# A change to a kernel

A Trainium2 kernel in raw Bass. Each change is traced through the code before it is run; then its result is given, and at the end why.

## The inputs

From the reference program:

~~~python
kernel_name = 'mk_adj_preln_d1_adj_r2_b0ef6a'
_drawn_inputs = setup_inputs
def setup_inputs(seed: int=0):
    np.random.seed(seed)
    _w = jnp.asarray
    def _rec_inputs():
        import jax
        import jax.numpy as jnp
        _gk = jax.random.key(seed)
        x = 7.22e-05 + 1 * jax.random.normal(jax.random.fold_in(_gk, 1), (8, 1024, 512), jnp.float32)
        _a = jax.random.bernoulli(jax.random.fold_in(_gk, 2), 0.0078125, (8, 1024, 1024))
        _a = jnp.logical_or(_a, jnp.swapaxes(_a, -1, -2))
        _a = jnp.logical_or(_a, jnp.eye(1024, dtype=bool))
        _af = _a.astype(jnp.float32)
        _af = _af * jax.random.uniform(jax.random.fold_in(_gk, 3), (8, 1024, 1024), jnp.float32, 0.05, 4.42607)
        adj = _af
        return (x, adj)
    x, adj = _rec_inputs()
    def _L0_gnn_setup():
        import jax, jax.numpy as jnp
        import numpy as np
        NUM_HEADS = 16
        key = jax.random.key(seed)
        ks = jax.random.split(key, 7)
        B, N, D = (16, 256, 512)
        return {'x': jax.random.normal(ks[0], (B, N, D), dtype=jnp.float32), 'spatial_encoding': jax.random.normal(ks[1], (B, N, N), dtype=jnp.float32), 'edge_encoding': jax.random.normal(ks[2], (B, N, N), dtype=jnp.float32), 'Wq': jax.random.normal(ks[3], (D, D), dtype=jnp.float32) * D ** (-0.5), 'Wk': jax.random.normal(ks[4], (D, D), dtype=jnp.float32) * D ** (-0.5), 'Wv': jax.random.normal(ks[5], (D, D), dtype=jnp.float32) * D ** (-0.5), 'Wo': jax.random.normal(ks[6], (D, D), dtype=jnp.float32) * D ** (-0.5)}
    _L0_gnn_all = _L0_gnn_setup()
    _L0_gnn_in = {k: v for k, v in _L0_gnn_all.items() if k in ('Wq', 'Wk', 'Wv', 'Wo')}
    del _L0_gnn_all
    return {'x': x, 'adj': adj, 'L0_gnn_Wq': _L0_gnn_in['Wq'], 'L0_gnn_Wk': _L0_gnn_in['Wk'], 'L0_gnn_Wv': _L0_gnn_in['Wv'], 'L0_gnn_Wo': _L0_gnn_in['Wo']}
def setup_inputs(seed=0):
    import zlib
    import numpy as np
    out = dict(_drawn_inputs(seed))
    spreads = {}
    factors = {'L0_gnn_Wq': 3.005, 'L0_gnn_Wk': 2.957}
    for name, (base, spread) in spreads.items():
        noise = np.random.default_rng([zlib.crc32(name.encode()), seed]).standard_normal(out[name].shape)
        drawn = base * np.exp(spread * noise) if base else spread * noise
        out[name] = jnp.asarray(drawn.astype(out[name].dtype))
    for name, factor in factors.items():
        out[name] = (out[name] * factor).astype(out[name].dtype)
    return out
~~~

## The kernel

This version passes the check below. Parts that the changes do not touch are left out, as marked.

~~~python
from contextlib import ExitStack
import concourse.bass as bass
from concourse import mybir
F32 = mybir.dt.float32
F32R = mybir.dt.float32r
ALU = mybir.AluOpType
ACT = mybir.ActivationFunctionType
P = 128
B, N, D = 8, 1024, 512
H = 16
HD = D // H
J = P // HD
G = H // J
T = N // P
KC = D // P
SLOTS = T * 8
BSLOTS = G * SLOTS
STEPS = G * T * J
EPS = 1e-5
SCALE = D ** -0.5
BIG = 3.0e38
T_LAG = 10
PV_LAG = 12
DVE_BLOCKS = (0, 3, 6)
TAIL = PV_LAG + 5
def plan():
    def four(s):
        return s, s + 1, s + 2, s + 3
    def two(s):
        return s, s, s + 1, s + 1
    parts = []
# ... lines 32 to 48 left out
        for unit, slots in sorted(where.items(), key=lambda kv: kv[1][0]):
# ... lines 50 to 52 left out
PLAN = plan()
def exists(g, unit, first, last):
    if first and g == 0 and (unit[0] == "o" or unit in (("rT", 1), ("rB", 1))):
        return False
    if first and g == 0 and unit == ("q", 1):
        return False
    return not (last and g == G - 1 and (unit == ("q", 0) or unit[0] in ("hT", "k", "vT", "v")))
def ranks(first, last):
    order = [(g, u) for _, g, u, p, _ in PLAN if p == 0 and exists(g, u, first, last)]
    return {x: n for n, x in enumerate(order)}
RANK = {(f, la): ranks(f, la) for f in (False, True) for la in (False, True)}
NORM_AT = [tuple(2 * SLOTS + 17 + 8 * t + n for n in (0, 1, 3)) for t in range(4)] + [
    tuple((G - 1) * SLOTS + 13 + 2 * (t - 4) + n for n in (0, 1, 4)) for t in range(4, T)]
INVERT_STEPS = 5
UNITS = len(RANK[False, False])
FIRST_UNITS = len(RANK[True, False])
HEAD = ([("hT", t) for t in range(4)] + [("k", 0)] + [("hT", t) for t in range(4, T)]
        + [("k", 1), ("q", 0), ("q", 1), ("vT", 0), ("v", 0), ("vT", 1), ("v", 1)])
SPLIT_AT = {0: "k", HEAD.index(("k", 0)): "q", HEAD.index(("q", 1)): "v"}
HEAD_UNITS = len(HEAD)
W_ORDER = "kvq"
FIRST_ORDER = "kqv"
SPLIT = ("hT", "k", "q")
HEAD_SPLITS = sum(u[0] in SPLIT for u in HEAD)
SPLITS = [x for x in RANK[False, False] if x[1][0] in SPLIT]
LACK = UNITS - FIRST_UNITS
def fed(b, g, unit):
    if unit == ("q", 1):
        return b, g
    return (b, g + 1) if g + 1 < G else (b + 1, 0)
def adj_gnn(nc, x, adj, wq, wk, wv, wo, ident_in, pick_in, out):
    with ExitStack() as ctx:
        def sb(name, shape, dt=F32):
            return ctx.enter_context(nc.sbuf_tensor(name, shape, dt))
        def psum(name, shape):
            return ctx.enter_context(nc.psum_tensor(name, shape, F32))
        def sem(name):
            return ctx.enter_context(nc.semaphore(name))
        ident = sb("ident", [P, P])
        pick = sb("pick", [32, 4, P], F32R)
        half = sb("half", [P, 1])
        w_part = sb("w_part", [P, 2, 2, KC, P], F32R)
        wo_sb = sb("wo_sb", [P, KC, D])
        xbuf = sb("xbuf", [P, 4, D])
# ... lines 97 to 100 left out
        hT_hi = sb("hT_hi", [P, KC, N], F32R)
# ... lines 102 to 106 left out
        v_sb = sb("v_sb", [P, 2, T, P])
# ... lines 108 to 113 left out
        rinv_parts = sb("rinv_parts", [P, 32], F32R)
        rT = sb("rT", [32, P], F32R)
        oT = sb("oT", [P, G, N])
        scores = psum("scores", [P, 2, N])
        blockT = psum("blockT", [P, 2, J * P])
        o_acc = psum("o_acc", [P, D])
        side = psum("side", [P, D])
        w_split = {n: nc.dram_tensor(f"w{n}_split", (P, 2, KC, D), F32, kind="Internal").ap() for n in "qkv"}
        def chunks(room):
            return room.rearrange("p a (c o) -> p (a c) o", o=D)
# ... lines 124 to 129 left out
        part = part_hi[:, :], part_lo[:, :]
        first_part = {("k", 0): part, ("q", 1): part,
                      ("q", 0): tuple(probs[:, 1, 0, c * D:(c + 1) * D].bitcast(F32R) for c in range(2)),
                      ("k", 1): tuple(probs[:, 1, 1, c * D:(c + 1) * D].bitcast(F32R) for c in range(2))}
# ... lines 134 to 136 left out
        w_lo_set = sem("w_lo_set")
# ... lines 138 to 151 left out
        side_computed = sem("side_computed")
        hi_split = sem("hi_split")
        side_retired = sem("side_retired")
# ... lines 155 to 168 left out
        def wait(eng, s, value):
            if not isinstance(value, int) or value > 0:
                eng.wait_ge(s, value)
        def wait_apart(eng, s, value):
            wait(eng, s, value)
            if not isinstance(value, int):
                eng.sem_inc(passed, 1)
        def unit_index(b, first, last, g, unit):
            r = RANK[first, last][g, unit]
            if first:
                return HEAD_UNITS + r
            return b * UNITS + (HEAD_UNITS - LACK) + r
        def split_index(b, g, unit):
            return HEAD_SPLITS - 1 + b * len(SPLITS) + SPLITS.index((g, unit))
        def w_slot(g, n):
            return (g * 3 + W_ORDER.index(n) - 3) % 2
        def w_count(b, g, n):
            return (b * (G * 3 // 2) + (g * 3 + W_ORDER.index(n) - 3) // 2 + 1) * 16
        def end_index(n):
            return (B - 1) * UNITS + (HEAD_UNITS - LACK) + len(RANK[False, True]) + n
        def brought(eng, i_tile, mi):
            if mi in DVE_BLOCKS:
                wait(eng, dve_brought, i_tile * len(DVE_BLOCKS) + DVE_BLOCKS.index(mi) + 1)
            else:
                acts = [m for m in range(8) if m not in DVE_BLOCKS]
                wait(eng, act_brought, i_tile * len(acts) + acts.index(mi) + 1)
        def bodies(eng, body, tail):
            body(0, True, False)
            with eng.Fori(1, B - 1) as b:
                body(b, False, False)
            body(B - 1, False, True)
            tail()
        def units_ending(kap, first, last):
            return [(g, u) for s, g, u, _, end in PLAN if s == kap and end and exists(g, u, first, last)]
        @block.sync
        def _(sp):
            def load_x(b, t, after_norm):
                if after_norm:
                    if t >= 4:
                        wait_apart(sp, y_stored[t % 4], (b * 2 + 1) * 16)
                sp.dma_start(xbuf[:, t % 4, :], x[b, t * P:(t + 1) * P, :]).then_inc(x_loaded[t % 4], 16)
            def load_w(g, n):
                slot = w_slot(g, n)
                sp.dma_start(w_part[:, slot].bitcast(F32), w_split[n][:, :, :, g * P:(g + 1) * P]).then_inc(w_loaded[slot], 16)
            def stack_k(buf, c, index, parts=part):
                hi, lo = parts
                wait_apart(sp, side_retired, index + 1)
                for j in range(J):
                    for quad, rows in enumerate((hi, lo, hi, lo)):
                        sp.dma_start(k_stack[quad * HD:(quad + 1) * HD, buf, j, c * D:(c + 1) * D].bitcast(F32),
                                     rows[j * HD:(j + 1) * HD, :].bitcast(F32)).then_inc(k_stacked[c][j], 16)
            def stack_q(c, index, used, parts=part):
                hi, lo = parts
                wait_apart(sp, side_retired, index + 1)
                wait_apart(sp, qk_done, used)
                for j in range(J):
                    for quad, rows in enumerate((hi, hi, lo, lo)):
                        sp.dma_start(q_stack[quad * HD:(quad + 1) * HD, j, c * D:(c + 1) * D].bitcast(F32),
                                     rows[j * HD:(j + 1) * HD, :].bitcast(F32)).then_inc(q_stacked[c][j], 16)
            def keep_w(n):
                i = FIRST_ORDER.index(n)
                for half_of, done in enumerate((w_hi_set, w_lo_set)):
                    wait(sp, done, i + 1)
                    sp.dma_start(w_split[n][:, half_of], w_first[n][half_of].bitcast(F32)).then_inc(w_kept[n], 16)
            def store_y(b, t, index):
                wait_apart(sp, side_retired, index + 1)
                sp.dma_start(out[b, t * P:(t + 1) * P, :], xbuf[:, t % 4, :]).then_inc(y_stored[t % 4], 16)
            sp.dma_start(ident[:, :], ident_in).then_inc(const_loaded, 16)
            for t in range(4):
                load_x(0, t, False)
# ... lines 239 to 242 left out
            for t in range(4, T):
                wait(sp, side_computed, HEAD.index(("hT", t - 4)) + 1)
                load_x(0, t, False)
            stack_k(0, 0, HEAD.index(("k", 0)))
# ... lines 247 to 250 left out
            stack_k(0, 1, HEAD.index(("k", 1)), first_part["k", 1])
            wait(sp, side_computed, HEAD.index(("q", 1)) + 1)
            wait(sp, w_kept["q"], 32)
            stack_q(0, HEAD.index(("q", 0)), 0, first_part["q", 0])
# ... lines 255 to 257 left out
            keep_w("v")
            sp.dma_start(wo_sb[:, :, :], wo.rearrange("(c p) o -> p c o", p=P)).then_inc(wo_loaded, 16)
            wait(sp, w_kept["v"], 32)
            load_w(1, "v")
            wait(sp, side_computed, HEAD.index(("vT", 1)) + 1)
            def body(b, first, last):
                for kap in range(BSLOTS):
                    g, lam = kap // SLOTS, kap % SLOTS
                    for gu, u in units_ending(kap - 1, first, last):
                        index = unit_index(b, first, last, gu, u)
                        bf, gf = fed(b, gu, u)
                        if u in (("k", 1), ("q", 1), ("vT", 1)):
                            nb, ng, nn = bf, gf, {"k": "q", "vT": "k", "q": "v"}[u[0]]
                            if u[0] != "k":
                                nb, ng = (bf, gf + 1) if gf + 1 < G else (bf + 1, 0)
                            if not (last and (ng == 0)):
                                wait_apart(sp, side_computed, index + 1)
                                load_w(ng, nn)
                        if u[0] == "k":
                            stack_k((gu + 1) % 2, u[1], index)
                        if u[0] == "q":
                            stack_q(u[1], index, b * STEPS + gu * T * J + (T * J // 2 if u[1] == 0 else 0))
                        if u[0] == "o":
                            store_y(b - 1, u[1], index)
                            if u[1] < 4:
                                load_x(b - 1, u[1] + 4, True)
                        if u[0] == "hT" and u[1] < 4:
                            wait_apart(sp, side_computed, index + 1)
                            load_x(b + 1, u[1] + 4, False)
                    if g == G - 1 and not last and lam % 8 == 7:
                        t = lam // 8
                        wait_apart(sp, max_done, b * STEPS + (g * T + t) * J + J)
                        sp.dma_start(adj_sb[:, t, :], adj[b + 1, t * P:(t + 1) * P, :]).then_inc(adj_loaded[t], 16)
                    if g == 1 and lam in (10, 12, 14, 16) and not last:
                        t = (lam - 10) // 2
                        if not first:
                            wait_apart(sp, y_stored[t], b * 2 * 16)
                        load_x(b + 1, t, False)
                    if g == G - 1 and lam in (52, 54, 56, 58):
                        t = (lam - 52) // 2
                        if last:
                            wait_apart(sp, y_stored[t], b * 2 * 16)
                        else:
                            wait_apart(sp, side_computed, unit_index(b, first, last, g, ("hT", t + 4)) + 1)
                        load_x(b, t, True)
            def tail():
                for t in range(T):
                    store_y(B - 1, t, end_index(2 + t))
                    if t < 4:
                        load_x(B - 1, t + 4, True)
                for i in range(4):
                    wait_apart(sp, y_stored[i], B * 2 * 16)
            bodies(sp, body, tail)
        @block.tensor
        def _(pe):
            def side_part(b, g, unit, p, end, index, head=False):
                kind, c = unit
                if p == 0:
                    wait(pe, side_retired, index)
                if kind == "hT":
                    wait(pe, normed, b * T + c + 1)
                    for i in range(KC):
                        last = nc.tensor.transpose(side[:, i * P:(i + 1) * P],
                                                   xbuf[:, c % 4, i * P:(i + 1) * P], ident[:, :])
                elif kind in ("k", "q", "vT"):
                    n = kind[0]
                    slot = w_slot(g, n)
                    if head:
                        if p == 0:
                            wait(pe, w_hi_set, FIRST_ORDER.index(n) + 1)
                            wait(pe, w_lo_set, FIRST_ORDER.index(n) + 1)
                        weights = [w_first[n][w][:, p, 0:P] for w in range(2)]
                    else:
                        if p == 0 and unit != ("q", 1):
                            wait(pe, w_loaded[slot], w_count(b, g, n))
                        weights = [w_part[:, slot, w, p, :] for w in range(2)]
                    for i, (w, h) in enumerate(((0, hT_hi), (0, hT_lo), (1, hT_hi))):
                        last = nc.tensor.matmul(side[:, :], weights[w], h[:, p, c * D:(c + 1) * D],
                                                start=p == 0 and i == 0, stop=p == KC - 1 and i == 2)
                elif kind == "v":
                    for i in range(4):
                        last = nc.tensor.transpose(side[:, i * P:(i + 1) * P], v_sb[:, g % 2, c * 4 + i, :],
                                                   ident[:, :])
                elif kind == "rT":
                    wait(pe, r_ready, b * G * 2 + g * 2 + c + 1)
                    last = nc.tensor.transpose(side[0:32, 0:P], rinv_parts[:, :].bitcast(F32), ident[:, :])
                elif kind == "rB":
                    for i in range(4):
                        last = nc.tensor.matmul(side[:, i * P:(i + 1) * P], pick[:, i, :], rT[:, :],
                                                start=True, stop=True)
                elif kind == "o":
                    if p == 0 and c == 0:
                        wait(pe, wo_loaded, 16)
                    last = nc.tensor.matmul(side[:, :], oT[:, p, c * P:(c + 1) * P], wo_sb[:, p, :],
                                            start=p == 0, stop=p == KC - 1)
                if end:
                    last.then_inc(side_computed, 1)
            def transposes(tile, t, mi):
                if mi == 0:
                    wait(pe, exp_done, tile * J + J)
                if mi >= 2:
                    brought(pe, tile, mi - 2)
                else:
                    brought(pe, tile - 1, mi + 6)
                for j in range(J):
                    last = nc.tensor.transpose(blockT[:, mi % 2, j * P:(j + 1) * P],
                                               probs[:, t % 2, j, mi * P:(mi + 1) * P], ident[:, :])
                last.then_inc(block_done, 1)
            def products(tile, half_index, gi, t, mi):
                brought(pe, tile, mi)
                if mi == 0 and t % 4 == 0:
                    wait(pe, o_brought, half_index)
                for j in range(J):
                    last = nc.tensor.matmul(o_acc[j * HD:(j + 1) * HD, (t % 4) * P:(t % 4 + 1) * P],
                                            v_sb[:, gi % 2, mi, j * HD:(j + 1) * HD],
                                            probsT[:, mi % 4, j * P:(j + 1) * P],
                                            start=mi == 0, stop=mi == 7, tile_position=(0, j * HD))
                last.then_inc(pv_done, 1)
            wait(pe, const_loaded, 16)
            for n, unit in enumerate(HEAD):
                for p in range(1 if unit[0] in ("hT", "v") else 4):
                    side_part(0, 0, unit, p, unit[0] in ("hT", "v") or p == 3, n, head=True)
            def body(b, first, last):
                for kap in range(BSLOTS + (TAIL if last else 0)):
                    g, t, mi = kap // SLOTS, kap % SLOTS // 8, kap % 8
                    if kap < BSLOTS and mi % 2 == 0:
                        j = mi // 2
                        s = kap // 2
                        if t == 0:
                            for c in range(2):
                                wait(pe, k_stacked[c][j], (b * G + g + 1) * 16 * 4)
                        if t % 4 == 0:
                            wait(pe, q_stacked[t // 4][j], (b * G + g + 1) * 16 * 4)
                        wait(pe, exp_done, b * STEPS + s - 1)
                        for c in range(2):
                            mm = nc.tensor.matmul(scores[:, s % 2, c * D:(c + 1) * D],
                                                  q_stack[:, j, t * P:(t + 1) * P],
                                                  k_stack[:, g % 2, j, c * D:(c + 1) * D], start=True, stop=True)
                        mm.then_inc(qk_done, 1)
                    i = kap - T_LAG
                    if not (first and i < 0) and i < BSLOTS:
                        transposes(b * G * T + i // 8, i // 8 % T, i % 8)
                    for s, gu, u, p, end in PLAN:
                        if s != kap or not exists(gu, u, first, last):
                            continue
                        if u[0] == "hT":
                            bb, gg = b + 1, 0
                        elif u[0] in ("k", "q", "vT", "v"):
                            bb, gg = fed(b, gu, u)
                        elif u in (("rT", 1), ("rB", 1)):
                            bb, gg = b, gu - 1
                        else:
                            bb, gg = b, gu
                        side_part(bb, gg, u, p, end, unit_index(b, first, last, gu, u))
                    if kap % 2 == PV_LAG % 2:
                        continue
                    for i in (kap - PV_LAG - 1, kap - PV_LAG):
                        if not (first and i < 0) and i < BSLOTS:
                            products(b * G * T + i // 8, b * G * 2 + i // 32, i // SLOTS % G, i // 8 % T, i % 8)
            def tail():
                for n, unit in enumerate([("rT", 1), ("rB", 1)] + [("o", t) for t in range(T)]):
                    for p in range(4 if unit[0] == "o" else 1):
                        side_part(B - 1, G - 1, unit, p, unit[0] != "o" or p == 3, end_index(n))
            wait(pe, pick_set, 1)
            bodies(pe, body, tail)
        @block.scalar
        def _(act):
            def retire(b, g, unit, index, hi=part[0], head=False):
                kind, c = unit
                if kind == "hT":
                    act.wait_ge(side_computed, index + 1)
                    nc.scalar.activation(hT_hi[:, :, c * P:(c + 1) * P],
                                         side[:, :].rearrange("p (i n) -> p i n", i=KC), ACT.Relu
                                         ).then_inc(hi_split, 1)
                elif kind == "vT":
                    act.wait_ge(side_computed, index + 1)
                    nc.scalar.activation(v_sb[:, g % 2, c * 4:(c + 1) * 4, :],
                                         side[:, :].rearrange("p (i n) -> p i n", i=4), ACT.Copy
                                         ).then_inc(side_retired, 1)
                elif kind == "v":
                    act.wait_ge(side_computed, index + 1)
                    nc.scalar.activation(v_sb[:, g % 2, c * 4:(c + 1) * 4, :],
                                         side[:, :].rearrange("p (i n) -> p i n", i=4), ACT.Copy
                                         ).then_inc(side_retired, 1)
                elif kind == "k":
                    act.wait_ge(side_computed, index + 1)
                    if head:
                        wait(act, w_lo_set, c)
                    elif c == 0:
                        stacked(q_stacked[1], b * G + g)
                    else:
                        stacked(k_stacked[0], b * G + g + 1)
                    nc.scalar.activation(hi, side[:, :], ACT.Copy).then_inc(hi_split, 1)
                elif kind == "q":
                    act.wait_ge(side_computed, index + 1)
                    if head:
                        if c == 0:
                            wait(act, w_lo_set, 1)
                        else:
                            stacked(k_stacked[0], 1)
                    else:
                        stacked(k_stacked[1] if c == 0 else q_stacked[0], b * G + g + 1)
                    nc.scalar.activation(hi, side[:, :], ACT.Copy, scale=SCALE / 2).then_inc(hi_split, 1)
            def stacked(parts, count):
                for j in range(J):
                    wait(act, parts[j], count * 16 * 4)
            def bring(tile, mi):
                act.wait_ge(block_done, tile * 8 + mi + 1)
                wait(act, pv_done, tile * 8 + mi - 3)
                nc.scalar.activation(probsT[:, mi % 4, :], blockT[:, mi % 2, :], ACT.Copy).then_inc(act_brought, 1)
            def bring_o(half_index, pv_count, o_used):
                act.wait_ge(pv_done, pv_count)
                wait(act, side_computed, o_used)
                nc.scalar.activation(oT[:, half_index // 2 % G, half_index % 2 * D:(half_index % 2 + 1) * D],
                                     o_acc[:, :], ACT.Copy).then_inc(o_brought, 1)
            def split_w(n):
                wait(act, w_arrived[n], 16)
                if n == "v":
                    wait(act, w_kept["k"], 32)
                nc.scalar.activation(w_first[n][0], w_whole[n], ACT.Copy).then_inc(w_hi_set, 1)
            for n, unit in enumerate(HEAD):
                if n in SPLIT_AT:
                    split_w(SPLIT_AT[n])
                retire(0, 0, unit, n, first_part.get(unit, part)[0], head=True)
            def body(b, first, last):
                for kap in range(BSLOTS + (TAIL if last else 0)):
                    g, t, mi = kap // SLOTS, kap % SLOTS // 8, kap % 8
                    i = kap - T_LAG
                    if i % 8 not in DVE_BLOCKS and not (first and i < 0) and i < BSLOTS:
                        bring(b * G * T + i // 8, i % 8)
                    if kap < BSLOTS and mi % 2 == 1:
                        j, s = mi // 2, kap // 2
                        act.wait_ge(max_done, b * STEPS + s + 1)
                        if j == 0:
                            wait(act, block_done, (b * G * T + g * T + t - 1) * 8)
                        nc.scalar.activation(probs[:, t % 2, j, :], scores[:, s % 2, :], ACT.Exp,
                                             bias=neg_max[:, g % 2, t * J + j:t * J + j + 1], scale=-1.0,
                                             accum_out=row_sum[:, g % 2, t * J + j:t * J + j + 1]
                                             ).then_inc(exp_done, 1)
                    i = kap - PV_LAG
                    if i % 32 == 31 and not (first and i < 0) and i < BSLOTS:
                        hh = i // 32
                        o_used = 0
                        if hh in (0, 1) and not first:
                            o_used = unit_index(b, first, last, 0, ("o", 4 * hh + 3)) + 1
                        bring_o(hh, (b * BSLOTS) + i + 1, o_used)
                    for gu, u in units_ending(kap, first, last):
                        bb, gg = fed(b, gu, u) if u[0] in ("k", "q", "vT", "v") else (b, gu)
                        retire(bb, gg, u, unit_index(b, first, last, gu, u))
            bodies(act, body, lambda: None)
        @block.vector
        def _(dve):
            def norm_stats(b, t):
                slot = t % 4
                wait_apart(dve, moments_done, b * T + t)
                dve.wait_ge(x_loaded[slot], norm_loads(b, t))
                nc.vector.bn_stats(stats[:, :], xbuf[:, slot, :]).then_inc(stats_done, 1)
            def norm_moments(b, t):
                slot = t % 4
                wait_apart(dve, stats_done, b * T + t + 1)
                nc.vector.bn_aggr(moments[:, slot, :], stats[:, :]).then_inc(moments_done, 1)
            def norm_loads(b, t):
                before = 0 if isinstance(b, int) and b == 0 else 4 * b - 2
                return (before + t // 4 + 1) * 16
            def normalise(b, t):
                slot = t % 4
                dve.wait_ge(rstd_done, b * T + t + 1)
                nc.vector.tensor_scalar(xbuf[:, slot, :], xbuf[:, slot, :], moments[:, slot, 0:1],
                                        rstd[:, slot:slot + 1], ALU.subtract, ALU.mult).then_inc(normed, 1)
            def retire(b, g, unit, index, split=0, parts=part):
                kind, c = unit
                if kind in ("k", "q"):
                    dve.wait_ge(hi_split, split + 1)
                    nc.vector.scalar_tensor_tensor(parts[1], side[:, :], 1.0 if kind == "k" else SCALE / 2,
                                                   parts[0].bitcast(F32), ALU.mult, ALU.subtract
                                                   ).then_inc(side_retired, 1)
                elif kind == "hT":
                    dve.wait_ge(hi_split, split + 1)
                    nc.vector.scalar_tensor_tensor(hT_lo[:, :, c * P:(c + 1) * P],
                                                   side[:, :].rearrange("p (i n) -> p i n", i=KC), 0.0,
                                                   hT_hi[:, :, c * P:(c + 1) * P].bitcast(F32),
                                                   ALU.max, ALU.subtract).then_inc(side_retired, 1)
                elif kind == "rT":
                    dve.wait_ge(side_computed, index + 1)
                    nc.vector.tensor_copy(rT[:, :], side[0:32, 0:P]).then_inc(side_retired, 1)
                elif kind == "rB":
                    dve.wait_ge(side_computed, index + 1)
                    dve.wait_ge(o_brought, (b * G + g) * 2 + c + 1)
                    o_half = oT[:, g % G, c * D:(c + 1) * D]
                    nc.vector.tensor_tensor(o_half, side[:, :], o_half, ALU.mult).then_inc(side_retired, 1)
                elif kind == "o":
                    dve.wait_ge(side_computed, index + 1)
                    dve.wait_ge(x_loaded[c % 4], sum_loads(b, c))
                    nc.vector.tensor_tensor(xbuf[:, c % 4, :], side[:, :], xbuf[:, c % 4, :],
                                            ALU.add).then_inc(side_retired, 1)
            def sum_loads(b, t):
                if isinstance(b, int) and b == B - 1:
                    return (b * 4 + 2 + t // 4 + 1) * 16
                return (b * 4 + 4 + t // 4 + 1) * 16
            def invert(b, g, c, transposed, step):
                half_index = (b * G + g) * 2 + c
                cols = slice(16 * c, 16 * c + 16)
                rinv_hi = rinv_parts[:, 0:16]
                rinv_lo = rinv_parts[:, 16:32]
                rinv = rinv_lo.bitcast(F32)
                if step > 0:
                    dve.wait_ge(r_step, half_index * 5 + 1 + step)
                if step == 0:
                    dve.wait_ge(exp_done, (b * G + g) * T * J + 16 * (c + 1))
                    wait(dve, side_computed, transposed)
                    nc.vector.reciprocal(rinv, row_sum[:, g % 2, cols]).then_inc(r_step, 1)
                    nc.vector.tensor_scalar(keep[:, :], neg_max[:, g % 2, cols], 0.0, None,
                                            ALU.not_equal).then_inc(r_step, 1)
# ... lines 571 to 573 left out
                if step == 2:
                    nc.vector.tensor_tensor(rinv, rinv, keep[:, :], ALU.mult).then_inc(r_step, 1)
                if step == 3:
                    nc.vector.tensor_copy(rinv_hi, rinv).then_inc(r_step, 1)
                if step == 4:
                    nc.vector.tensor_tensor(rinv_lo, rinv, rinv_hi.bitcast(F32), ALU.subtract).then_inc(r_ready, 1)
            nc.vector.memset(half[:, :], -0.5).then_inc(half_set, 1)
            def split_w(n):
                dve.wait_ge(w_hi_set, FIRST_ORDER.index(n) + 1)
                nc.vector.tensor_tensor(w_first[n][1], w_whole[n], w_first[n][0].bitcast(F32), ALU.subtract
                                        ).then_inc(w_lo_set, 1)
            def retire_head(n):
                unit = HEAD[n]
                retire(0, 0, unit, n, sum(u[0] in SPLIT for u in HEAD[:n]), first_part.get(unit, part))
            norm_stats(0, 0)
            norm_moments(0, 0)
            for t in range(4):
                if t < 3:
                    norm_stats(0, t + 1)
                    norm_moments(0, t + 1)
                normalise(0, t)
            retire_head(0)
            split_w("k")
            retire_head(1)
            norm_stats(0, 4)
            norm_moments(0, 4)
            retire_head(2)
            normalise(0, 4)
            norm_stats(0, 5)
            norm_moments(0, 5)
            retire_head(3)
            normalise(0, 5)
            norm_stats(0, 6)
            norm_moments(0, 6)
            retire_head(4)
            normalise(0, 6)
            norm_stats(0, 7)
            norm_moments(0, 7)
            normalise(0, 7)
            split_w("q")
            dve.wait_ge(pick_loaded, 16)
            nc.vector.tensor_copy(pick[:, :, :], pick_whole).then_inc(pick_set, 1)
            for n in range(5, HEAD_UNITS):
                if n in SPLIT_AT:
                    split_w(SPLIT_AT[n])
                retire_head(n)
            def body(b, first, last):
                for kap in range(BSLOTS + (TAIL if last else 0)):
                    g, t, mi = kap // SLOTS, kap % SLOTS // 8, kap % 8
                    lam = kap % SLOTS
                    if kap < BSLOTS and mi % 2 == 0:
                        j, s = mi // 2, kap // 2
                        wait_apart(dve, qk_done, b * STEPS + s + 1)
                        if g == 0 and j == 0:
                            wait_apart(dve, adj_loaded[t], (b + 1) * 16)
                        nc.vector.tensor_tensor_reduce(
                            out=scores[:, s % 2, :], in0=scores[:, s % 2, :], in1=adj_sb[:, t, :], scale=-2.0,
                            scalar=BIG, op0=ALU.add, op1=ALU.min,
                            accum_out=neg_max[:, g % 2, t * J + j:t * J + j + 1]).then_inc(max_done, 1)
                    i = kap - T_LAG
                    if i % 8 in DVE_BLOCKS and not (first and i < 0) and i < BSLOTS:
                        tile, m = b * G * T + i // 8, i % 8
                        dve.wait_ge(block_done, tile * 8 + m + 1)
                        wait(dve, pv_done, tile * 8 + m - 3)
                        nc.vector.tensor_copy(probsT[:, m % 4, :], blockT[:, m % 2, :]).then_inc(dve_brought, 1)
                    for s, gu, u, _, _ in PLAN:
                        step = kap - (s - INVERT_STEPS - 1)
                        if u[0] == "rT" and 0 <= step < INVERT_STEPS and exists(gu, u, first, last):
                            gg = gu - 1 if u[1] == 1 else gu
                            invert(b, gg, u[1], rt_last(b, first, last, gu, u), step)
                    step = kap - (BSLOTS + 7)
                    if last and 0 <= step < INVERT_STEPS:
                        invert(b, G - 1, 1, unit_index(b, first, last, G - 1, ("rT", 0)) + 1, step)
                    if not last:
                        for t2, slots in enumerate(NORM_AT):
                            for step, s in zip((norm_stats, norm_moments, normalise), slots):
                                if s == kap:
                                    step(b + 1, t2)
                    for gu, u in units_ending(kap, first, last):
                        bb, gg = (b, gu)
                        if u[0] in ("k", "q", "vT", "v"):
                            bb, gg = fed(b, gu, u)
                        elif u[0] == "hT":
                            bb = b + 1
                        elif u[0] == "rB" and u[1] == 1:
                            bb, gg = (b, gu - 1) if gu > 0 else (b - 1, G - 1)
                        elif u[0] == "o":
                            bb = b - 1
                        retire(bb, gg, u, unit_index(b, first, last, gu, u),
                               split_index(b, gu, u) if u[0] in SPLIT else 0)
            def rt_last(b, first, last, gu, u):
                if u == ("rT", 0):
                    if first and gu == 0:
                        return 0
                    return unit_index(b, first, last, gu, ("rT", 1)) + 1
                if gu > 0:
                    return unit_index(b, first, last, gu - 1, ("rT", 0)) + 1
                return b * UNITS + (HEAD_UNITS - LACK) - (UNITS - RANK[False, False][G - 1, ("rT", 0)]) + 1
            def tail():
                retire(B - 1, G - 1, ("rT", 1), end_index(0))
                retire(B - 1, G - 1, ("rB", 1), end_index(1))
                for t in range(T):
                    retire(B - 1, G - 1, ("o", t), end_index(2 + t))
            bodies(dve, body, tail)
        @block.gpsimd
        def _(pool):
            pool.wait_ge(half_set, 1)
            with pool.Fori(0, B) as b:
                for t in range(T):
                    slot = t % 4
                    wait_apart(pool, moments_done, b * T + t + 1)
                    nc.gpsimd.tensor_scalar(var_eps[:, slot:slot + 1], moments[:, slot, 1:2], EPS, None,
                                            ALU.add).then_inc(eps_added, 1)
                    pool.wait_ge(eps_added, b * T + t + 1)
                    nc.gpsimd.tensor_tensor(rstd[:, slot:slot + 1], var_eps[:, slot:slot + 1], half[:, :],
                                            ALU.pow).then_inc(rstd_done, 1)
def kernel(x, adj, L0_gnn_Wq, L0_gnn_Wk, L0_gnn_Wv, L0_gnn_Wo):
# ... lines 691 to 693 left out
    pick = np.zeros((2, 4, J, 4, J, HD), np.float32)
# ... lines 695 to 705 left out
    aps = [nc.dram_tensor(n, a.shape, mybir.dt.from_np(a.dtype), kind="ExternalInput").ap() for n, a in arrays.items()]
    out = nc.dram_tensor("out", (B, N, D), F32, kind="ExternalOutput").ap()
# ... lines 708 to 711 left out
~~~

## The check

Each version is built for the chip and then run in the instruction-level simulator with its race detector on. The run must end, and the outputs must be finite and agree with the reference within bounds. A version can fail by a data race, a semaphore race, a deadlock, NaN or inf, wrong values, a read of memory that it has not written, or a refusal by the build. The simulator fills memory that was never written with NaN and refuses most reads of bytes that still belong to an earlier tile.

## Change 1, to the kernel above

~~~diff
--- before.py
+++ after.py
@@ -68,8 +68,10 @@
 FIRST_UNITS = len(RANK[True, False])
 HEAD = ([("hT", t) for t in range(4)] + [("k", 0)] + [("hT", t) for t in range(4, T)]
         + [("k", 1), ("q", 0), ("q", 1), ("vT", 0), ("v", 0), ("vT", 1), ("v", 1)])
-SPLIT_AT = {0: "k", HEAD.index(("k", 0)): "q", HEAD.index(("q", 1)): "v"}
+SPLIT_AT = {2: "k", HEAD.index(("k", 0)): "q", HEAD.index(("q", 1)): "v"}
 HEAD_UNITS = len(HEAD)
+END = ([("o", t) for t in range(4)] + [("rT", 1), ("rB", 1)]
+       + [("o", t) for t in range(4, T)])
 W_ORDER = "kvq"
 FIRST_ORDER = "kqv"
 SPLIT = ("hT", "k", "q")
@@ -184,8 +186,14 @@
             return (g * 3 + W_ORDER.index(n) - 3) % 2
         def w_count(b, g, n):
             return (b * (G * 3 // 2) + (g * 3 + W_ORDER.index(n) - 3) // 2 + 1) * 16
-        def end_index(n):
-            return (B - 1) * UNITS + (HEAD_UNITS - LACK) + len(RANK[False, True]) + n
+        def end_index(unit):
+            return (B - 1) * UNITS + (HEAD_UNITS - LACK) + len(RANK[False, True]) + END.index(unit)
+        def score_bank(n):
+            return scores[:, n % 4 // 2, n % 2 * D:(n % 2 + 1) * D]
+        def head_bank(n):
+            return score_bank(n) if HEAD[n][0] in SPLIT else side[:, :]
+        def end_bank(unit):
+            return score_bank(unit[1]) if unit[0] == "o" else side[:, :]
         def brought(eng, i_tile, mi):
             if mi in DVE_BLOCKS:
                 wait(eng, dve_brought, i_tile * len(DVE_BLOCKS) + DVE_BLOCKS.index(mi) + 1)
@@ -302,7 +310,7 @@
                         load_x(b, t, True)
             def tail():
                 for t in range(T):
-                    store_y(B - 1, t, end_index(2 + t))
+                    store_y(B - 1, t, end_index(("o", t)))
                     if t < 4:
                         load_x(B - 1, t + 4, True)
                 for i in range(4):
@@ -310,14 +318,14 @@
             bodies(sp, body, tail)
         @block.tensor
         def _(pe):
-            def side_part(b, g, unit, p, end, index, head=False):
+            def side_part(b, g, unit, p, end, index, head=False, bank=side[:, :], behind=0):
                 kind, c = unit
                 if p == 0:
-                    wait(pe, side_retired, index)
+                    wait(pe, side_retired, index - behind)
                 if kind == "hT":
                     wait(pe, normed, b * T + c + 1)
                     for i in range(KC):
-                        last = nc.tensor.transpose(side[:, i * P:(i + 1) * P],
+                        last = nc.tensor.transpose(bank[:, i * P:(i + 1) * P],
                                                    xbuf[:, c % 4, i * P:(i + 1) * P], ident[:, :])
                 elif kind in ("k", "q", "vT"):
                     n = kind[0]
@@ -332,23 +340,23 @@
                             wait(pe, w_loaded[slot], w_count(b, g, n))
                         weights = [w_part[:, slot, w, p, :] for w in range(2)]
                     for i, (w, h) in enumerate(((0, hT_hi), (0, hT_lo), (1, hT_hi))):
-                        last = nc.tensor.matmul(side[:, :], weights[w], h[:, p, c * D:(c + 1) * D],
+                        last = nc.tensor.matmul(bank[:, :], weights[w], h[:, p, c * D:(c + 1) * D],
                                                 start=p == 0 and i == 0, stop=p == KC - 1 and i == 2)
                 elif kind == "v":
                     for i in range(4):
-                        last = nc.tensor.transpose(side[:, i * P:(i + 1) * P], v_sb[:, g % 2, c * 4 + i, :],
+                        last = nc.tensor.transpose(bank[:, i * P:(i + 1) * P], v_sb[:, g % 2, c * 4 + i, :],
                                                    ident[:, :])
                 elif kind == "rT":
                     wait(pe, r_ready, b * G * 2 + g * 2 + c + 1)
-                    last = nc.tensor.transpose(side[0:32, 0:P], rinv_parts[:, :].bitcast(F32), ident[:, :])
+                    last = nc.tensor.transpose(bank[0:32, 0:P], rinv_parts[:, :].bitcast(F32), ident[:, :])
                 elif kind == "rB":
                     for i in range(4):
-                        last = nc.tensor.matmul(side[:, i * P:(i + 1) * P], pick[:, i, :], rT[:, :],
+                        last = nc.tensor.matmul(bank[:, i * P:(i + 1) * P], pick[:, i, :], rT[:, :],
                                                 start=True, stop=True)
                 elif kind == "o":
                     if p == 0 and c == 0:
                         wait(pe, wo_loaded, 16)
-                    last = nc.tensor.matmul(side[:, :], oT[:, p, c * P:(c + 1) * P], wo_sb[:, p, :],
+                    last = nc.tensor.matmul(bank[:, :], oT[:, p, c * P:(c + 1) * P], wo_sb[:, p, :],
                                             start=p == 0, stop=p == KC - 1)
                 if end:
                     last.then_inc(side_computed, 1)
@@ -376,7 +384,8 @@
             wait(pe, const_loaded, 16)
             for n, unit in enumerate(HEAD):
                 for p in range(1 if unit[0] in ("hT", "v") else 4):
-                    side_part(0, 0, unit, p, unit[0] in ("hT", "v") or p == 3, n, head=True)
+                    side_part(0, 0, unit, p, unit[0] in ("hT", "v") or p == 3, n, head=True, bank=head_bank(n),
+                              behind=3 if unit[0] in ("hT", "q") else 0)
             def body(b, first, last):
                 for kap in range(BSLOTS + (TAIL if last else 0)):
                     g, t, mi = kap // SLOTS, kap % SLOTS // 8, kap % 8
@@ -415,29 +424,35 @@
                         if not (first and i < 0) and i < BSLOTS:
                             products(b * G * T + i // 8, b * G * 2 + i // 32, i // SLOTS % G, i // 8 % T, i % 8)
             def tail():
-                for n, unit in enumerate([("rT", 1), ("rB", 1)] + [("o", t) for t in range(T)]):
+                for unit in END:
+                    behind = {("o", 1): 1, ("o", 2): 2, ("o", 3): 3}.get(unit, 0)
+                    if unit in (("o", 5), ("o", 6), ("o", 7)):
+                        behind = unit[1] - 4
+                    if unit[0][0] == "r":
+                        behind = 4 if unit == ("rT", 1) else 0
                     for p in range(4 if unit[0] == "o" else 1):
-                        side_part(B - 1, G - 1, unit, p, unit[0] != "o" or p == 3, end_index(n))
+                        side_part(B - 1, G - 1, unit, p, unit[0] != "o" or p == 3, end_index(unit),
+                                  bank=end_bank(unit), behind=behind)
             wait(pe, pick_set, 1)
             bodies(pe, body, tail)
         @block.scalar
         def _(act):
-            def retire(b, g, unit, index, hi=part[0], head=False):
+            def retire(b, g, unit, index, hi=part[0], head=False, bank=side[:, :]):
                 kind, c = unit
                 if kind == "hT":
                     act.wait_ge(side_computed, index + 1)
                     nc.scalar.activation(hT_hi[:, :, c * P:(c + 1) * P],
-                                         side[:, :].rearrange("p (i n) -> p i n", i=KC), ACT.Relu
+                                         bank[:, :].rearrange("p (i n) -> p i n", i=KC), ACT.Relu
                                          ).then_inc(hi_split, 1)
                 elif kind == "vT":
                     act.wait_ge(side_computed, index + 1)
                     nc.scalar.activation(v_sb[:, g % 2, c * 4:(c + 1) * 4, :],
-                                         side[:, :].rearrange("p (i n) -> p i n", i=4), ACT.Copy
+                                         bank[:, :].rearrange("p (i n) -> p i n", i=4), ACT.Copy
                                          ).then_inc(side_retired, 1)
                 elif kind == "v":
                     act.wait_ge(side_computed, index + 1)
                     nc.scalar.activation(v_sb[:, g % 2, c * 4:(c + 1) * 4, :],
-                                         side[:, :].rearrange("p (i n) -> p i n", i=4), ACT.Copy
+                                         bank[:, :].rearrange("p (i n) -> p i n", i=4), ACT.Copy
                                          ).then_inc(side_retired, 1)
                 elif kind == "k":
                     act.wait_ge(side_computed, index + 1)
@@ -447,7 +462,7 @@
                         stacked(q_stacked[1], b * G + g)
                     else:
                         stacked(k_stacked[0], b * G + g + 1)
-                    nc.scalar.activation(hi, side[:, :], ACT.Copy).then_inc(hi_split, 1)
+                    nc.scalar.activation(hi, bank[:, :], ACT.Copy).then_inc(hi_split, 1)
                 elif kind == "q":
                     act.wait_ge(side_computed, index + 1)
                     if head:
@@ -457,7 +472,7 @@
                             stacked(k_stacked[0], 1)
                     else:
                         stacked(k_stacked[1] if c == 0 else q_stacked[0], b * G + g + 1)
-                    nc.scalar.activation(hi, side[:, :], ACT.Copy, scale=SCALE / 2).then_inc(hi_split, 1)
+                    nc.scalar.activation(hi, bank[:, :], ACT.Copy, scale=SCALE / 2).then_inc(hi_split, 1)
             def stacked(parts, count):
                 for j in range(J):
                     wait(act, parts[j], count * 16 * 4)
@@ -478,7 +493,7 @@
             for n, unit in enumerate(HEAD):
                 if n in SPLIT_AT:
                     split_w(SPLIT_AT[n])
-                retire(0, 0, unit, n, first_part.get(unit, part)[0], head=True)
+                retire(0, 0, unit, n, first_part.get(unit, part)[0], head=True, bank=head_bank(n))
             def body(b, first, last):
                 for kap in range(BSLOTS + (TAIL if last else 0)):
                     g, t, mi = kap // SLOTS, kap % SLOTS // 8, kap % 8
@@ -524,31 +539,31 @@
                 dve.wait_ge(rstd_done, b * T + t + 1)
                 nc.vector.tensor_scalar(xbuf[:, slot, :], xbuf[:, slot, :], moments[:, slot, 0:1],
                                         rstd[:, slot:slot + 1], ALU.subtract, ALU.mult).then_inc(normed, 1)
-            def retire(b, g, unit, index, split=0, parts=part):
+            def retire(b, g, unit, index, split=0, parts=part, bank=side[:, :]):
                 kind, c = unit
                 if kind in ("k", "q"):
                     dve.wait_ge(hi_split, split + 1)
-                    nc.vector.scalar_tensor_tensor(parts[1], side[:, :], 1.0 if kind == "k" else SCALE / 2,
+                    nc.vector.scalar_tensor_tensor(parts[1], bank[:, :], 1.0 if kind == "k" else SCALE / 2,
                                                    parts[0].bitcast(F32), ALU.mult, ALU.subtract
                                                    ).then_inc(side_retired, 1)
                 elif kind == "hT":
                     dve.wait_ge(hi_split, split + 1)
                     nc.vector.scalar_tensor_tensor(hT_lo[:, :, c * P:(c + 1) * P],
-                                                   side[:, :].rearrange("p (i n) -> p i n", i=KC), 0.0,
+                                                   bank[:, :].rearrange("p (i n) -> p i n", i=KC), 0.0,
                                                    hT_hi[:, :, c * P:(c + 1) * P].bitcast(F32),
                                                    ALU.max, ALU.subtract).then_inc(side_retired, 1)
                 elif kind == "rT":
                     dve.wait_ge(side_computed, index + 1)
-                    nc.vector.tensor_copy(rT[:, :], side[0:32, 0:P]).then_inc(side_retired, 1)
+                    nc.vector.tensor_copy(rT[:, :], bank[0:32, 0:P]).then_inc(side_retired, 1)
                 elif kind == "rB":
                     dve.wait_ge(side_computed, index + 1)
                     dve.wait_ge(o_brought, (b * G + g) * 2 + c + 1)
                     o_half = oT[:, g % G, c * D:(c + 1) * D]
-                    nc.vector.tensor_tensor(o_half, side[:, :], o_half, ALU.mult).then_inc(side_retired, 1)
+                    nc.vector.tensor_tensor(o_half, bank[:, :], o_half, ALU.mult).then_inc(side_retired, 1)
                 elif kind == "o":
                     dve.wait_ge(side_computed, index + 1)
                     dve.wait_ge(x_loaded[c % 4], sum_loads(b, c))
-                    nc.vector.tensor_tensor(xbuf[:, c % 4, :], side[:, :], xbuf[:, c % 4, :],
+                    nc.vector.tensor_tensor(xbuf[:, c % 4, :], bank[:, :], xbuf[:, c % 4, :],
                                             ALU.add).then_inc(side_retired, 1)
             def sum_loads(b, t):
                 if isinstance(b, int) and b == B - 1:
@@ -584,7 +599,7 @@
                                         ).then_inc(w_lo_set, 1)
             def retire_head(n):
                 unit = HEAD[n]
-                retire(0, 0, unit, n, sum(u[0] in SPLIT for u in HEAD[:n]), first_part.get(unit, part))
+                retire(0, 0, unit, n, sum(u[0] in SPLIT for u in HEAD[:n]), first_part.get(unit, part), head_bank(n))
             norm_stats(0, 0)
             norm_moments(0, 0)
             for t in range(4):
@@ -593,27 +608,24 @@
                     norm_moments(0, t + 1)
                 normalise(0, t)
             retire_head(0)
+            retire_head(1)
             split_w("k")
-            retire_head(1)
-            norm_stats(0, 4)
-            norm_moments(0, 4)
             retire_head(2)
-            normalise(0, 4)
-            norm_stats(0, 5)
-            norm_moments(0, 5)
             retire_head(3)
-            normalise(0, 5)
-            norm_stats(0, 6)
-            norm_moments(0, 6)
-            retire_head(4)
-            normalise(0, 6)
-            norm_stats(0, 7)
-            norm_moments(0, 7)
-            normalise(0, 7)
+            for t in range(4, T):
+                norm_stats(0, t)
+                norm_moments(0, t)
+                if t > 4:
+                    normalise(0, t - 1)
+                if t == 6:
+                    retire_head(4)
+            normalise(0, T - 1)
+            for n in range(5, 9):
+                retire_head(n)
             split_w("q")
             dve.wait_ge(pick_loaded, 16)
             nc.vector.tensor_copy(pick[:, :, :], pick_whole).then_inc(pick_set, 1)
-            for n in range(5, HEAD_UNITS):
+            for n in range(9, HEAD_UNITS):
                 if n in SPLIT_AT:
                     split_w(SPLIT_AT[n])
                 retire_head(n)
@@ -670,10 +682,8 @@
                     return unit_index(b, first, last, gu - 1, ("rT", 0)) + 1
                 return b * UNITS + (HEAD_UNITS - LACK) - (UNITS - RANK[False, False][G - 1, ("rT", 0)]) + 1
             def tail():
-                retire(B - 1, G - 1, ("rT", 1), end_index(0))
-                retire(B - 1, G - 1, ("rB", 1), end_index(1))
-                for t in range(T):
-                    retire(B - 1, G - 1, ("o", t), end_index(2 + t))
+                for unit in END:
+                    retire(B - 1, G - 1, unit, end_index(unit), bank=end_bank(unit))
             bodies(dve, body, tail)
         @block.gpsimd
         def _(pool):
~~~

### Trace

1. Hunks, in order.
   - `SPLIT_AT` moves ACT's split of k from unit 0 to unit 2. `END` is new: o0–o3, rT1, rB1, o4–o7.
   - `end_index` takes a unit. `score_bank`, `head_bank` and `end_bank` map units to the four 2 KiB banks of `scores`, or to `side`.
   - SP's tail `store_y` uses the new index.
   - PE `side_part` gains `bank` and `behind`. Head units hT and q get `behind=3`; the tail has its own table.
   - ACT and DVE `retire` read `bank`.
   - DVE's head is reordered: split k after unit 1, norm tiles 4–7 one ahead, units 5–8 retired before split q.
   - DVE's tail follows `END`.

2. Bank geometry. `scores` is [P, 2, 1024] fp32, 8 KiB per partition. `score_bank(n)` gives halves (0,0), (0,1), (1,0), (1,1), each 512 fp32, so each is one bank. With `blockT` (2), `o_acc` and `side`, that makes 8 banks, so PSUM does not grow. TensorE writes and VectorE or ScalarE reads in PSUM are legal.

3. Head numbering: hT0–3 are 0–3, k0 4, hT4–7 are 5–8, k1 9, q0 10, q1 11, vT0 12, v0 13, vT1 14, v1 15. Units 0–11 use bank n%4; 12–15 use `side`. Is a bank rewritten before its previous unit, n−4, is retired? That needs `side_retired` ≥ n−3.
   - hT4 (n=5) waits 2 and follows unit 1 in bank 1.
   - hT7 (n=8) waits 5 and follows unit 4.
   - q0 waits 7 and follows unit 6. q1 waits 8 and follows unit 7.
   - k0 waits 4 and k1 waits 9, both stricter.

   DVE increments `side_retired` only after `hi_split`, so ACT's read is over too. Every distance is exact.

4. Do matmuls read finished hT? k0 reads columns 0–511 after `side_retired` ≥ 4, which is hT0–3, hi and lo. k1 reads columns 512–1023 after ≥ 9, covering hT7 at n=8. q1's own wait is only 8, but k1's wait for 9 came earlier in the PE stream. vT0 waits 12.

5. Can two producers blur `side_retired`? ACT increments it for vT and v, DVE for the rest. PE starts vT0 only at ≥ 12, after all twelve DVE increments, and v0 at ≥ 13. An ACT increment cannot stand in for a DVE one.

6. Does the first body reuse `scores` safely? Scores for s=0 and s=1 are issued after PE passed ≥ 12 at vT0, so all head banks have been read. `exp_done` at s−1 adds nothing for those two steps and is not needed.

7. Deadlock in the head?
   - ACT: retire 0, 1, split k, retire 2, 3, split q, retire 4. DVE: normalise 0–3, retire 0, 1, split k (needs `w_hi_set` 1, ACT after unit 1), retire 2, 3.
   - PE hT0–3 need only `normed`. k0 then has `side_retired` 4 and `w_lo_set` 1.
   - `load_x` for tiles 4–7 waits `side_computed` 1–4, reached without DVE's later work.
   - DVE `retire_head(4)` at t=6 needs ACT's k0, behind split q, which waits only `w_arrived`. Retire 5–8 need hT4–7; hT7's wait of 5 is met by retire 4, and all normalises precede.
   - Split q needs `w_hi_set` 2, already given; then k1 proceeds.

   No cycle appears among the printed lines.

8. Norm pipeline. At t=5: stats 5, moments 5, normalise 4. `norm_stats` waits `moments_done` ≥ t before overwriting `stats`; `bn_aggr` waits `stats_done`. Moments 5 goes to slot 1, normalise 4 reads slot 0. Pool writes `rstd` slot t%4 after `moments_done` t+1, and normalise waits `rstd_done` t+1. Slot 0's older readers, normalise 0's included, were issued before stats 4, and retire 0 depends through PE on `normed` 1, so they have completed.

9. DVE's split of q now follows retire 8, so `side_retired` 9 no longer implies `w_lo_set` 2. Who relied on that? k1's ACT retire writes `probs[:, 1, 1, ...]`, guarded by `wait(act, w_lo_set, c)`, c=1: it asks only that k's split be done. If that room held q's unsplit weights there would be a race. The room table is left out. The printed guard is for the k split, as is q0's on `probs[:, 1, 0, ...]`, and the two halves together are one 2048-element weight room, which fits k's. No printed line puts q there.

10. Other users of q's split: PE q0 waits `w_lo_set` 2 explicitly, and `keep_w` waits i+1. `stack_k(0, 1)` waits `side_retired` 10, still after split q on DVE. `stack_k(0, 0)` waits 5, which did not follow split q before the change either. ACT writes v's hi at unit 11, after `side_computed` 11 covers k1's reads and after `w_kept["k"]`.

11. `part` reuse: q1's hi waits `stacked(k_stacked[0], 1)`, so the DMAs reading k0's parts have landed in full. The lo write on DVE follows `hi_split`. q0 and k1 have separate rooms. The earlier PE starts are thus covered on the SBUF side.

12. Tail, base = `end_index(("o", 0))`.
   - o0–o3 have indices base+0..3 less 0–3, so each waits base.
   - rT1: base+4−4 = base. rB1: base+5.
   - o4: base+6; o5–o7: base+7−1, base+8−2, base+9−3, all base+6.

   o4–o7 reuse banks 0–3 only after o0–o3 retire. rT1 takes `side` after every body unit retired; rB1 waits for rT1.

13. Data for the early o units: o0–o3 read `oT` columns 0–511, half c=0 of all four groups. Only rT1 and rB1 of the last group are deferred, and they scale columns 512–1023. The rB0 units are body units, retired below base. o4–o7 wait base+6, hence rB1, which itself waits `o_brought`.

14. Are `scores` free in the tail? PE's transposes of the last tile waited `exp_done` for `tile * J + J` with the last tile, so every Exp has read its scores, and each Exp followed `max_done`. o0 then overwrites bank 0 safely.

15. Order at the end: DVE retires in `END` order, matching PE's. `rinv_parts` is filled by `invert` in the body's extra slots, before DVE's tail, and rT1 waits `r_ready`. SP stores o0–o3 by the new indices, reloads x after `y_stored`, and DVE's o4–o7 wait `sum_loads`. Nothing waits on a later entry.

16. PSUM access by two engines: the Trainium skill's PSUM page makes bank × quadrant the collision unit. Concurrent units sit in different banks, and the same bank is handed over by `side_retired`. Each accumulating unit (k, q, vT, o) has its bank to itself while its group is open, so its `start` clears no open group's bits.

17. Weighing: no fault was found. The riskiest new access is a head or tail write to a `scores` bank, closed by `wait(pe, side_retired, index - behind)` and, at the end, by the last `exp_done` wait. What remains uncertain is the unseen room aliasing of step 9. The forecast is a pass.

Verdict before the run: it passes the check (chance of passing: 88 in 100).

### Result

The version passed the check.

## Why change 1 passed

A near version failed with a data race:

~~~text
RaceCondition: Single-core race (core 0)
READ(hT_hi) without proper synchronization with prior op WRITE(hT_hi) which is Activation instruction #4, but this READ is only synchronized with Activation instructions through #3.
Prior Instruction I-13515 : ACT Activation wait:S[side_computed]>=3 out=[dt.float32r@hT_hi_set+256:[[4096, 128], [1024, 4], [1, 128]]] in=[dt.float32@scores_set+1024:[[2048, 128], [1, 512]], 0, 1, 0] func=ActivationFunctionType.Relu  update:S[hi_split]++1
[cut]
~~~

From that version to this one:

~~~diff
--- before.py
+++ after.py
@@ -386,5 +386,5 @@
                 for p in range(1 if unit[0] in ("hT", "v") else 4):
                     side_part(0, 0, unit, p, unit[0] in ("hT", "v") or p == 3, n, head=True, bank=head_bank(n),
-                              behind=3 if unit[0] in SPLIT else 0)
+                              behind=3 if unit[0] in ("hT", "q") else 0)
             def body(b, first, last):
                 for kap in range(BSLOTS + (TAIL if last else 0)):
~~~

The easiest place to break is k0, unit 4 of `HEAD`. Its matmuls read `h[:, p, c * D:(c + 1) * D]` with c=0, columns 0–511, which hT0–3 write. `behind=3` frees only a bank, which needs unit n−4 retired; k0 needs units 0–3 complete. `behind=3 if unit[0] in ("hT", "q") else 0` leaves k0 waiting `side_retired` ≥ 4. DVE increments that after `hi_split`, so both hT halves are written.

The near version used `unit[0] in SPLIT`, which includes k: k0 waited only for 1. Its `w_hi_set` and `w_lo_set` waits reach ACT's k split, issued after hT0 and hT1. That makes three activations, matching "only synchronized with Activation instructions through #3". Activation #4 waits `side_computed` ≥ 3, reads `scores_set+1024` and writes `hT_hi_set+256`: this is hT2. The message cuts off the reader; only the k units' waits differ between the two versions, and of these k0 alone reads columns 256–383, so it is k0's matmul.

q0 and q1 may keep 3: k1 waits for 9 earlier on PE, and that covers every hT. The deciding rule, that a consumer must wait for the write it reads, comes from the message and from the code's counts.

The trace in hindsight. The forecast was right. Step 4 decided it, by separating k0's data wait (`side_retired` ≥ 4) from step 3's bank distances, with k1's 9 covering q0 and q1. Recounted: k0 is unit 4, hT4–7 are 5–8, k1 is 9, and o4–o7 all wait base+6. Step 9 rested on left-out lines for which room the weights occupy, and its "fits k's" was a guess; the pass settles that doubt for the simulator only. Timing on a chip was not run.

To carry over. When a wait is loosened because outputs now rotate over several banks, check each unit's input reads separately from bank reuse: a unit that consumes all the preceding units' results needs the full count unless an earlier wait on its engine already covers it.
